# A change to a kernel

A Trainium2 kernel in Tile for eight cores. Each change is traced through the code before it is run; then its result is given, and at the end why.

## The inputs

From the reference program:

~~~python
kernel_name = 'mk_sandwich_d2_jaxref_r8_121982'
~~~

The reference program's inputs, by name, type and shape, before any split over the cores:

~~~text
L0_attn_X: bfloat16 [2, 1024, 128]
L0_attn_W_qkv: bfloat16 [128, 3072]
L0_attn_W_out: bfloat16 [1024, 128]
L0_ffn_norm_weight: bfloat16 [128]
L0_ffn_router_w: bfloat16 [8, 128]
L0_ffn_sw1: bfloat16 [128, 512]
L0_ffn_sb1: bfloat16 [512]
L0_ffn_sw2: bfloat16 [512, 128]
L0_ffn_sb2: bfloat16 [128]
L0_ffn_ew1: bfloat16 [8, 128, 512]
L0_ffn_eb1: bfloat16 [8, 512]
L0_ffn_ew2: bfloat16 [8, 512, 128]
L0_ffn_eb2: bfloat16 [8, 128]
L1_attn_Wq: bfloat16 [2048, 128]
L1_attn_Wk: bfloat16 [2048, 128]
L1_attn_Wv: bfloat16 [2048, 128]
L1_attn_Wo: bfloat16 [128, 2048]
L1_attn_lambda_q1: bfloat16 [8, 128]
L1_attn_lambda_k1: bfloat16 [8, 128]
L1_attn_lambda_q2: bfloat16 [8, 128]
L1_attn_lambda_k2: bfloat16 [8, 128]
L1_attn_rms_scale: bfloat16 [256]
L1_ffn_w1_w: bfloat16 [512, 128]
L1_ffn_w1_s: bfloat16 [512]
L1_ffn_w2_w: bfloat16 [512, 128]
L1_ffn_w2_s: bfloat16 [512]
L1_ffn_h1_w: bfloat16 [512, 512]
L1_ffn_h1_s: bfloat16 [512]
L1_ffn_h2_w: bfloat16 [512, 512]
L1_ffn_h2_s: bfloat16 [512]
L1_ffn_w3_w: bfloat16 [128, 512]
L1_ffn_w3_s: bfloat16 [128]
~~~

## The kernel

This version passes the check below. Parts that the changes do not touch are left out, as marked.

~~~python
import math
import concourse.bass as bass
from concourse import mybir
from concourse.masks import make_identity
AF = mybir.ActivationFunctionType
ALU = mybir.AluOpType
AX = mybir.AxisListType.X
ENG = mybir.EngineType
BF, F16, F32, I32, U32 = (
    mybir.dt.bfloat16,
    mybir.dt.float16,
    mybir.dt.float32,
    mybir.dt.int32,
    mybir.dt.uint32,
# ... lines 15 to 32 left out
    return spec
class Clock:
    def __init__(self):
# ... lines 36 to 51 stand in the diff
            return 500.0 if n <= 64 else 150 + 1.1 * n
        n = max([n] + [i.free_size() for i in ins if not i.dtype == BF])
        return 70 + (1.05 if wide else 0.55) * n + 60 * sum(1 for i in ins if i.free_size() == 1)
    def see(self, e, name, a, kw):
        aps = [v for v in a if isinstance(v, bass.AP)]
        out = kw.get("out")
        if out is None:
# ... lines 59 to 61 left out
        ins = aps + [v for k, v in kw.items() if isinstance(v, bass.AP) and k not in ("out", "accum_out")]
        outs = [out] + ([kw["accum_out"]] if kw.get("accum_out") is not None else [])
# ... lines 64 to 78 left out
        self.mark = max(self.mark, end + lat)
# ... lines 80 to 87 left out
            return r
        return call
class Stream:
# ... lines 91 to 96 stand in the diff
    V, S, G, T = Engine(ck, "D", nc.vector), Engine(ck, "A", nc.scalar), Engine(ck, "G", nc.gpsimd), Engine(ck, "P", nc.tensor)
    out = outs[0]
    with (
        tc.tile_pool(name="cst", bufs=1) as cst,
        tc.tile_pool(name="ps", bufs=1, space=bass.MemoryType.PSUM) as ps,
    ):
        cur = {}
        bank = {}
        def free_at(tag):
            n = bank.get(tag, [None])[0]
            return max(ck.w.get(n, 0.0), ck.r.get(n, 0.0))
        def ptile(tag, shape, dt=F32):
            n = 2 if tag == "S" else 1
            t = ps.tile(shape, dt, name="ps" + tag, tag=tag, bufs=n)
            q = bank.setdefault(tag, [])
            if len(q) == n:
                ck.r[t[:].name] = free_at(tag)
                q.pop(0)
            q.append(t[:].name)
            return t
        def wk(shape, dt, name, **kw):
            return cur["wk"].tile(shape, dt, name=name, **kw)
# ... lines 119 to 131 left out
        G.memset(rows[:], 0.0)
# ... lines 133 to 179 left out
        id32 = cst.tile([128, 128], F32, name="id32")
        make_identity(nc, id32[:])
        ones32 = cst.tile([128, 128], F32, name="ones32")
# ... lines 183 to 187 left out
        mhalf = cst.tile([128, 8], F32, name="mhalf")
        G.memset(mhalf[:], -0.5)
        onesb = cst.tile([128, 1], BF, name="onesb")
# ... lines 191 to 195 left out
        for r in range(2):
            G.memset(cbt[r][:, 8:9], 1.0)
        idb = cst.tile([128, 128], BF, name="idb")
        idh = cst.tile([128, 128], F16, name="idh")
        V.tensor_copy(idb[:], id32[:])
        V.tensor_copy(idh[:], id32[:])
        ident = {F32: id32, BF: idb, F16: idh}
# ... lines 203 to 215 left out
        side_tags = ["A", "B"]
        timed = [False]
        slots = [False]
        def now():
            return ck.t["P"]
        def acq(*tags):
            while True:
                free = [t for t in tags if not held.get(t) and (not timed[0] or free_at(t) <= now() + 150)]
                if free:
                    t = min(free, key=free_at)
                    held[t] = True
                    return t
                yield POLL
        def rel(t):
            held[t] = False
        def run(g):
            while True:
                try:
                    next(g)
                except StopIteration as e:
                    return e.value
        side = []
        def add(gen, prio, low=False):
            side.append(Stream(gen, prio, low))
            side.sort(key=lambda x: x.prio)
        def pump(lo=-1, hi=99):
            for x in list(side):
                if not lo <= x.prio <= hi or x.gate > now() + 50 or ck.t["D"] > now() + (500 if x.low else 2500):
                    continue
                ck.mark = 0.0
                print("STEP %d %s"%(now(), x.gen.gi_code.co_name))
                try:
                    y = next(x.gen)
                except StopIteration:
                    side.remove(x)
# ... lines 251 to 259 stand in the diff
                return True
            return False
        def wait_for(cond):
            n = 0
            while not cond():
                if not pump():
                    ck.t["P"] += 50
                    n += 1
                    assert n < 20000, [(x.gen.gi_code.co_name, x.gate, now()) for x in side]
        def fill(end, slack, urgent=900):
            first = True
            while first or now() + 300 < end + slack:
                if pump():
                    first = False
                elif now() + 50 < end:
                    ck.t["P"] += 50
                else:
                    break
            while now() + 300 < end + urgent and pump(0, 1.5):
                pass
        def evac(dst, src):
            if timed[0] and not slots[0] and ck.t["A"] < ck.t["D"] + 100:
                S.copy(dst, src)
            else:
                V.tensor_copy(dst, src)
        def exchange(dst, src, pattern, kind):
            with tc.collective(replica_groups=GROUPS, shared_outs=[dst[:]], sems=1) as cc:
                (recv,) = cc.sems
                inc = cc.remote_dma_broadcast_einops(dst[:], src, remote_sem=recv, **{kind: pattern})
                cc.wait_inc(recv, inc, acquire=[dst[:]])
            ck.t["G"] = max(ck.t["G"], ck.w.get(src.name, 0.0)) + 300
            ck.w[dst[:].name] = ck.t["G"] + 3300
        def network(safe):
            D0 = F32 if safe else F16
            D1 = F32 if safe else BF
            sfx = "s" if safe else "f"
            NW = 514 if safe else 520
            def guard():
                sq = wk([128, 384], BF, "sq", bufs=1)
                acc = wk([128, 2], F32, "sqacc")
                S.activation(sq[:], W[:], AF.Square, accum_out=acc[:, 0:1])
                S.activation(sq[:, 0:128], Wo0[:], AF.Square, accum_out=acc[:, 1:2])
                pg = ptile("E", [128, 2, 128])
                for i in range(2):
                    T.matmul(pg[:, i, :], lhsT=W[:, i:384:3], rhs=W[:, i:384:3], start=True, stop=True)
                yield
                gr = wk([128, 2, 128], BF, "gr", bufs=1)
                V.tensor_tensor(out=gr[:], in0=pg[:], in1=bd[:].unsqueeze(1).to_broadcast([128, 2, 128]), op=ALU.mult)
                pf = ptile("B", [128, 2])
                T.matmul(pf[:], lhsT=ones32[:], rhs=acc[:], start=True, stop=True)
                pm = ptile("O", [128, 2, 128])
                T.matmul(pm[:, 0, :], lhsT=gr[:, 0, :], rhs=gr[:, 1, :], start=True, stop=True)
                T.matmul(pm[:, 1, :], lhsT=gr[:, 1, :], rhs=gr[:, 0, :], start=True, stop=True)
# ... lines 313 to 324 left out
                pt = ptile("B", [128, 2])
# ... lines 326 to 351 left out
            xc = [st([128, 128], F32, "xc", tag="xc%d" % b) for b in range(2)]
            mu = [st([128, 2], F32, "mu", tag="mu%d" % b) for b in range(2)]
# ... lines 354 to 360 left out
            def norm0(b, half, fast):
                sl = slice(4 * half, 4 * half + 4)
                cs = range(4 * half, 4 * half + 4)
                s6 = wk([128, 4, 6], F32, "s6")
                rs = wk([128, 4], F32, "rs0", bufs=2)
                ve = wk([128, 4], F32, "ve0")
# ... lines 367 to 386 left out
            def flip0(b, half, h, tag, eng):
                pt = ptile(tag, [128, 4, 128], D0)
# ... lines 389 to 448 left out
            def safe_probs(score, scale):
# ... lines 450 to 455 left out
                V.tensor_scalar(out=nm[:], in0=m[:], scalar1=-scale, scalar2=0.0, op0=ALU.mult, op1=ALU.add)
# ... lines 457 to 459 left out
                for n in range(2):
                    pt = ptile("A", [128, 4, 128])
                    for c in range(4):
                        T.transpose(pt[:, c, :], e[:, 4 * n + c, :], id32[:])
                    V.tensor_copy(pT[:, 4 * n : 4 * n + 4, :], pt[:])
                return pT
            snd, rcv = [None, None], [None, None]
            def send_tile(b):
                snd[b] = st([128, 8, 128], D0, "snd", tag="snds" if safe else "snd%d" % b)
            def normalize(Os):
                On = wk([128, 4, 128], D0, "On", tag="On" + sfx)
# ... lines 471 to 473 left out
                for j in range(2):
                    V.tensor_tensor(out=On[:, :, 64 * j : 64 * j + 64], in0=Os[j][:, :, 0:64], in1=rl[:, j, :].unsqueeze(2).to_broadcast([128, 4, 64]), op=ALU.mult)
                return On
            def post0(b, qh, On):
                t = yield from acq(*side_tags)
                pt = ptile(t, [128, 4, 128], D0)
                for g in range(4):
                    T.transpose(pt[:, g, :], On[:, g, :], ident[D0][:])
                OT = wk([128, 4, 128], D0, "OT", tag="OT" + sfx)
                V.tensor_copy(OT[:], pt[:])
                rel(t)
                yield
                t = yield from acq(*side_tags)
                po = ptile(t, [128, 4, 128])
                for g in range(4):
                    T.matmul(po[:, g, :], lhsT=OT[:, g, :], rhs=Wod[:], start=True, stop=True)
                if qh == 0:
                    send_tile(b)
                V.tensor_copy(snd[b][:, 4 * qh : 4 * qh + 4, :], po[:])
                rel(t)
                if qh == 1:
                    rcv[b] = st([128, 8, 128], D0, "rcv", tag="rcvs" if safe else "rcv%d" % b)
                    exchange(rcv[b], snd[b][:], "R p S f -> S p R f", "rearrange")
            def l0_safe(b):
                for qh in range(2):
                    Os = [ptile("OE"[j], [128, 4, 65]) for j in range(2)]
                    for j in range(2):
                        hs = slice(64 * j, 64 * j + 64)
                        for g in range(4):
                            pT = safe_probs(lambda s, n: T.matmul(s[:, n, :], lhsT=QT[b][hs, 4 * qh + g, :], rhs=KT[b][hs, 4 * n : 4 * n + 4, :], start=True, stop=True), SC0)
                            for c in range(8):
# ... lines 505 to 548 stand in the diff
            for b in range(2):
                src1[b] = st([128, 258], D1, "src1", tag="src1%d" % b)
# ... lines 551 to 566 stand in the diff
                V.tensor_scalar(out=nT[:], in0=pn[:], scalar1=vec[:, 36:37], scalar2=0.0, op0=ALU.mult, op1=ALU.add)
                rel(t)
# ... lines 569 to 575 stand in the diff
                    T.matmul(pl[:], lhsT=nT[:], rhs=vec[:, 37:45], start=True, stop=True)
                    z = wk([128, 8], F32, "z", tag="z%d" % b, bufs=1)
                    V.tensor_scalar(out=z[:], in0=pl[:], scalar1=-1.0, scalar2=80.0, op0=ALU.mult, op1=ALU.min)
                    rel(t)
# ... lines 580 to 589 left out
                    V.max_index(out=ix[:], in_max=mx[:], in_values=pr[:])
                    sm = wk([128, 1], F32, "sm", tag="sm%d" % b, bufs=1)
                    V.tensor_scalar(out=sm[:], in0=mx[:, 0:1], scalar1=mx[:, 1:2], scalar2=1e-6, op0=ALU.add, op1=ALU.add)
# ... lines 593 to 612 stand in the diff
                    yield from router()
                te = yield from acq(*reversed(side_tags))
# ... lines 615 to 621 stand in the diff
                    for c in range(4):
                        T.matmul(ph[:, c, :], lhsT=ew1[:, e, c * 128 : (c + 1) * 128], rhs=nTb[:], start=True, stop=e not in PE_BIAS)
                        if e in PE_BIAS:
                            T.matmul(ph[:, c, :], lhsT=rows[0:36, :], rhs=idb[0:36, 4 * e + c : 4 * e + c + 1].to_broadcast([36, 128]), start=False, stop=True)
                    hb = wk([128, 4, 128], BF, "hb", tag="hb%d" % (0 if not timed[0] else b), bufs=4)
                    if e in PE_BIAS and timed[0] and (not slots[0] or ck.t["A"] < ck.t["D"] - 1500):
                        S.activation(hb[:], ph[:], AF.Relu)
                    elif e in PE_BIAS:
                        V.tensor_scalar(out=hb[:], in0=ph[:], scalar1=0.0, scalar2=0.0, op0=ALU.max, op1=ALU.add)
                    else:
                        V.tensor_tensor(out=hb[:], in0=ph[:], in1=nb1[:, 4 * e : 4 * e + 4].unsqueeze(2).to_broadcast([128, 4, 128]), op=ALU.max)
                    hbs[e] = hb
                    rel(t)
                def w2(e):
                    for c in range(4):
                        T.matmul(eo[:, e % 4, :], lhsT=hbs[e][:, c, :], rhs=ew2[:, e, c, :], start=(c == 0), stop=(c == 3 and e < 8))
                    if e == 8:
                        T.matmul(eo[:, 0, :], lhsT=cT[:], rhs=cbias[:], start=False, stop=True)
                def fold(e):
                    na = wk([128, 128], F32, "facc", tag="facc%d" % b, bufs=3)
                    if e == 0:
                        V.tensor_scalar(out=na[:], in0=eo[:, 0, :], scalar1=cb[:, 0:1], scalar2=0.0, op0=ALU.mult, op1=ALU.add)
                    else:
                        V.scalar_tensor_tensor(out=na[:], in0=eo[:, e % 4, :], scalar=cb[:, e : e + 1], in1=acc[0][:], op0=ALU.mult, op1=ALU.add)
                    acc[0] = na
                done = [0]
                def folds(n):
# ... lines 649 to 687 stand in the diff
                for mq in range(4):
                    t = yield from acq(*side_tags)
                    pq = ptile(t, [128, 4, 128])
                    for i in range(4):
                        m = 4 * mq + i
                        T.matmul(pq[:, i, :], lhsT=com["t"][:, m // 2, (m % 2) * 128 : (m % 2) * 128 + 128], rhs=src1[b][:, 130:258], start=True, stop=True)
                    qt = st([128, 4, 128], D1, "q1", tag="q1%d%s" % (mq, "s" if safe else "%d" % b))
                    evac(qt[:], pq[:])
                    Q1[b][mq] = qt
                    rel(t)
# ... lines 698 to 703 left out
            def l1_exp(i, s):
                b, o, c = i // 16, i // 8 % 2, i % 8
                pt = cur["pp"].tile([128, 8, 128], BF, name="P", tag="P", bufs=20)
# ... lines 707 to 713 stand in the diff
                    tu = yield from (acq("O", "E") if slots[0] or safe else acq("O", "E", "A", "B"))
                    U = ptile(tu, [128, 2, 129])
                    for i in range(2):
                        if safe:
                            qm = Q1[b][h // 2][:, (2 * h + i) % 4, :]
                            pT = safe_probs(lambda s, n: [T.matmul(s[:, n, 128 * k : 128 * k + 128], lhsT=qm, rhs=ag[b][:, 4 * n + k, 130:258], start=True, stop=True) for k in range(4)], SC1)
                        for c in range(8):
# ... lines 721 to 782 stand in the diff
                yield
                ta = yield from acq(*side_tags)
# ... lines 785 to 791 left out
                V.scalar_tensor_tensor(out=gg[:], in0=th[:], scalar=1.0, in1=pa[:], op0=ALU.add, op1=ALU.mult)
                rel(ta)
                t = yield from acq(*side_tags)
# ... lines 795 to 798 left out
                hb = wk([128, 4, 128], BF, "hb1", tag="hb1%d" % b, bufs=1)
                V.scalar_tensor_tensor(out=hb[:], in0=gg[:], scalar=0.5, in1=pc[:], op0=ALU.mult, op1=ALU.mult)
                rel(t)
                return hb
            def ffn1_b(b, hb):
                for wT in (h1T, h2T):
                    t = yield from acq(*side_tags)
                    pa = ptile(t, [128, 4, 128])
                    for oc in range(4):
                        for ic in range(4):
                            T.matmul(pa[:, oc, :], lhsT=wT[:, ic, oc * 128 : (oc + 1) * 128], rhs=hb[:, ic, :], start=(ic == 0), stop=(ic == 3))
                    hb = wk([128, 4, 128], BF, "hb2", tag="hb2%d" % b)
                    S.activation(hb[:], pa[:], AF.Gelu)
                    rel(t)
                    yield
                t = yield from acq(*side_tags)
# ... lines 815 to 825 stand in the diff
                cs = st([128, NW], D1, "cs")
                if safe:
# ... lines 828 to 836 left out
                t = yield from acq(*side_tags)
                pw = ptile(t, [128, 2, 128], D1)
                for e in range(2):
                    T.transpose(pw[:, e, :], wo[:, e * 128 : (e + 1) * 128], ident[D1][:])
                rsc = wk([128, 2], F32, "rsc")
                V.tensor_scalar(out=rsc[:], in0=vec[:, 62:64], scalar1=1.0 - LAMBDA_INIT, scalar2=0.0, op0=ALU.mult, op1=ALU.add)
                woT = wk([128, 2, 128], D1, "woT", tag="woT" + sfx, bufs=1)
                V.tensor_tensor(out=woT[:], in0=pw[:], in1=rsc[:].unsqueeze(2).to_broadcast([128, 2, 128]), op=ALU.mult)
                rel(t)
                yield
                t = yield from acq(*side_tags)
# ... lines 848 to 856 left out
                V.tensor_tensor(out=ll[:], in0=vec[:, 64:68:2], in1=vec[:, 65:68:2], op=ALU.mult)
                if safe:
                    V.tensor_copy(cs[:, 0:256], pa[:, 0:2, :].rearrange("p a b -> p (a b)"))
                    G.memset(cs[:, 513:514], 0.0)
# ... lines 861 to 863 left out
                rel(t)
                yield
                t = yield from acq(*side_tags)
                pl = ptile(t, [128, 2])
                T.matmul(pl[:], lhsT=ones32[:], rhs=ll[:], start=True, stop=True)
                le = wk([128, 2], F32, "le")
                V.tensor_scalar(out=le[:], in0=pl[:], scalar1=38.0, scalar2=0.0, op0=ALU.min, op1=ALU.add)
                rel(t)
# ... lines 872 to 875 left out
                tail = cs[:, 512:514] if safe else cs[:, 512:516].bitcast(F32)
                V.tensor_scalar(out=tail[:, 0:1], in0=ex[:, 0:1], scalar1=ex[:, 1:2], scalar2=LAMBDA_INIT, op0=ALU.subtract, op1=ALU.add)
                if not safe:
                    t = yield from acq(*side_tags)
                    pn = ptile(t, [128, 2, 128])
# ... lines 881 to 899 left out
                    pt = ptile(t, [128, 2])
# ... lines 901 to 914 left out
                tails = com["t"][:, :, 512:514] if safe else com["t"][:, :, 512:516].bitcast(F32)
                V.tensor_copy(lam[:], tails[:, :, 0])
                com["lam"] = lam
                if not safe:
                    oks = wk([128, 8], F32, "oks")
                    V.tensor_copy(oks[:], tails[:, :, 1])
# ... lines 921 to 923 left out
                    t = yield from acq(*side_tags)
                    pt = ptile(t, [128, 2])
                    T.matmul(pt[0:1, 0:1], lhsT=om[:], rhs=ones32[:, 0:1], start=True, stop=True)
                    V.tensor_scalar(out=fi[:], in0=pt[0:1, 0:1], scalar1=127.5, scalar2=0.0, op0=ALU.is_lt, op1=ALU.add)
                    rel(t)
            def prep_vec():
                t = yield from acq(*side_tags)
                pv = ptile(t, [128, 128], BF)
                T.transpose(pv[:], rows[:], idb[:])
                V.tensor_copy(vec[:], pv[:, 0:68])
                V.tensor_copy(vecb[:], pv[:, 0:36])
                V.tensor_scalar(out=nb1[:], in0=vec[:, 0:36], scalar1=-1.0, scalar2=0.0, op0=ALU.mult, op1=ALU.add)
                rel(t)
                yield
            def prep_ffn0():
                z = wk([128, 36, 9], BF, "zb", bufs=1)
                G.memset(z[:], 0.0)
                es = [e for e in range(9) if e not in PE_BIAS]
                for e in es:
                    G.tensor_copy(z[:, 4 * e : 4 * e + 4, e], vecb[:, 4 * e : 4 * e + 4])
                yield ew2
                t = yield from acq(*side_tags)
                pb = ptile(t, [128, 128])
                for e in es:
                    for c in range(4):
                        T.matmul(pb[0:9, :], lhsT=z[:, 4 * e + c, :], rhs=ew2[:, e, c, :], start=(e == es[0] and c == 0), stop=(e == es[-1] and c == 3))
                V.tensor_tensor(out=cbias[:], in0=pb[0:9, :], in1=b2[:], op=ALU.add)
                rel(t)
                cbdone["done"] = True
                return
                yield
            def prep_ffn1():
                dg = cur["st"].tile([128, 17, 128], BF, name="dg")
                for k in range(0, 17, 4):
                    yield
                    n = min(4, 17 - k)
                    V.tensor_tensor(out=dg[:, k : k + n, :], in0=idb[:].unsqueeze(1).to_broadcast([128, n, 128]), in1=vec[:, 45 + k : 45 + k + n].unsqueeze(2).to_broadcast([128, n, 128]), op=ALU.mult)
                yield w3n
                jobs = []
                for n, k0, dst in ((w1n, 0, w1T), (w2n, 4, w2T)):
                    jobs.append(([n[:, c, :] for c in range(4)], [k0 + c for c in range(4)], dst[:].rearrange("p (a b) -> p a b", a=4)))
                for n, k0, dst in ((h1n, 8, h1T), (h2n, 12, h2T)):
                    for oc in range(4):
                        jobs.append(([n[:, oc, 128 * c : 128 * c + 128] for c in range(4)], [k0 + oc] * 4, dst[:, :, oc * 128 : (oc + 1) * 128]))
                jobs.append(([w3n[:, 128 * c : 128 * c + 128] for c in range(4)], [16] * 4, w3T[:]))
                for blocks, ks, dst in jobs:
                    t = yield from acq(*side_tags)
                    pt = ptile(t, [128, 4, 128])
                    for c in range(4):
# ... lines 973 to 979 stand in the diff
                for b in range(2):
                    run(head_late(b)) if b else (head(b), proj(b, 0, 1, QT[b], gam[:], "A", "v"), own(b))
                    l0_safe(b)
                    if b == 0:
                        run(prep_l1())
                    run(ffn0(b))
# ... lines 986 to 992 stand in the diff
            timed[0] = True
            for t, at in ((x[0], 2.6), (W, 2.8), (Wo0, 2.9), (x[1], 3.5), (rows, 10), (wq1, 17), (wk1, 17.5), (wv1, 18), (wo1, 18.5), (ew2, 24), (b2, 25), (ew1, 27), (w1n, 28), (w2n, 28), (h1n, 28), (h2n, 28), (w3n, 28.5)):
                ck.w[t[:].name] = at * 1000.0
            def prep():
                yield rows
                yield from prep_vec()
                add(prep_ffn1(), 9, True)
                add(prep_l1(), 3.5)
            def tail_q0():
                t = yield from acq(*side_tags)
                proj(0, 0, 1, QT[0], gam[:], t, "v")
                rel(t)
                yield
# ... lines 1006 to 1016 left out
            def l0_values(i):
# ... lines 1018 to 1023 left out
                ck.t["P"] += 109
                if c == 7:
                    return normalize(Os[0])
            def post(i, On):
                b, qh = i // 16, i // 8 % 2
                yield On
                yield from post0(b, qh, On)
# ... lines 1031 to 1056 stand in the diff
                head(0)
                add(tail_q0(), 2)
# ... lines 1059 to 1064 stand in the diff
                        vnext = 0
                    pt = cur["pp"].tile([128, 2, 512], BF, name="P", tag="P", bufs=20)
                    S.activation(pt[:], ss.pop(i)[:], AF.Exp, scale=SC0)
                    print("EST0", i, ck.t["A"]-900)
                    P[0][i] = pt
                    end = ck.t["A"]
                    while vnext < i and (vnext % 8 or vnext == 0 or vnext < i - 1):
                        On = l0_values(vnext)
                        if On is not None:
                            add(post(vnext, On), 0)
                        vnext += 1
                    if i == 5:
                        own(0)
# ... lines 1078 to 1089 stand in the diff
                wait_for(lambda: ag[0] is not None and com.get("lam") is not None)
                qd = [False, False]
                def queries(b):
                    yield from l1_q(b)
                    yield ag[b]
                    qd[b] = True
# ... lines 1096 to 1101 stand in the diff
                add(both(1), 4)
                for i in range(32):
                    b, o, c = i // 16, i // 8 % 2, i % 8
# ... lines 1105 to 1107 left out
                    print("EST1", i, ck.t["A"]-900)
                    end = ck.t["A"]
                    if c == 7:
                        add(values(b, o), 0)
                    if not asked and ag[1] is not None:
                        asked = True
                        add(queries(1), 1)
                    if i == 14:
                        while not qd[1]:
                            if not asked and ag[1] is not None:
                                asked = True
                                add(queries(1), 1)
                            wait_for(lambda: qd[1] or (not asked and ag[1] is not None))
                    pump(0, 0)
                    pump(0.5, 3.5)
                    pump(0.5, 3.5)
                    fill(end, 200, 0)
                    if i + 2 < 32:
# ... lines 1126 to 1134 stand in the diff
            tc.tile_pool(name="fpp", bufs=1) as cur["pp"],
        ):
            network(False)
        held.clear()
        v = nc.values_load(fi[0:1, 0:1], min_val=0, max_val=1)
        with tc.If(v != 0):
            with (
                tc.tile_pool(name="sst", bufs=1) as cur["st"],
                tc.tile_pool(name="swk", bufs=1) as cur["wk"],
            ):
                network(True)
~~~

## The check

Each version is built for the chip and then run in the instruction-level simulator with its race detector on. The run must end, and the outputs must be finite and agree with the reference within bounds. A version can fail by a data race, a semaphore race, a deadlock, NaN or inf, wrong values, a read of memory that it has not written, or a refusal by the build. The simulator fills memory that was never written with NaN and refuses most reads of bytes that still belong to an earlier tile. Tile gives a tile its slot at its first write; tiles of one tag take their slots in the order in which the code first writes them, while other ready work may be reordered; a deadlock over slots is found when the kernel is built. The race detector takes semaphore waits and drains, with what follows from them, as order. Queue order serves between TensorE's matmuls and transposes, except in the row-tile case below; on another engine it does not order a compute instruction's write after an earlier compute instruction's read, whatever the distance. It also counts as data races, when nothing orders them, two engines on one PSUM bank and 32-partition quadrant, reads included; two matmuls from different row tiles of one tiling mode into one bank and quadrant; and two Pool instructions in which different Q7 cores both read or both write the same 16 partitions, the cores being counted from each operand's start partition. A wait on an engine's compute instruction covers its earlier compute instructions. Most reads of SBUF or PSUM bytes last written under another tensor's name are refused, padding included.

## Change 1, to the kernel above

~~~diff
--- before.py
+++ after.py
@@ -36,16 +36,17 @@
         self.t = {"P": 0.0, "A": 0.0, "D": 0.0, "G": 0.0}
         self.w, self.r, self.by = {}, {}, {}
         self.mark = 0.0
+        self.rate = 1.95
     def cost(self, e, name, out, ins, kw):
         n = out.free_size()
         wide = out.dtype == F32 or any(str(i.space).endswith("PSUM") for i in ins)
         if e == "P":
             l = kw.get("lhsT", ins[0])
             if l.dtype == F32:
-                return 2.1 * n + 60
+                return 4.1 * n / self.rate + 60
             if l.shape[0] == 64:
                 return 186.0
-            return n / 1.95 + (11 if n == 65 else 2)
+            return n / self.rate + (11 if n == 65 else 2)
         if e == "A":
             return 60 + 0.83 * n
         if e == "G":
@@ -91,6 +92,7 @@
     def __init__(self, gen, prio, low=False):
         self.gen, self.prio, self.low, self.gate = gen, prio, low, 0.0
 POLL = "poll"
+GO = "go"
 def kernel(tc, ins, outs):
     nc = tc.nc
     ck = Clock()
@@ -251,9 +253,9 @@
                     return True
                 if y is None:
                     x.gate = ck.mark
-                elif y is POLL:
+                elif y is POLL or y is GO:
                     x.gate = 0.0
-                    if ck.mark == 0.0:
+                    if ck.mark == 0.0 and y is POLL:
                         continue
                 else:
                     x.gate = ck.w.get(y[:].name, 0.0)
@@ -505,44 +507,50 @@
                                 T.matmul(Os[j][:, g, :], lhsT=pT[:, c, :], rhs=Va[b][:, c, j, :], start=(c == 0), stop=(c == 7))
                     run(post0(b, qh, normalize(Os)))
             var = [None, None]
-            def advance(b, o, eps, dt, name):
-                s6 = wk([128, 6], F32, "as6", tag="as6%d" % b)
+            def advance(b, o, eps, dt, name, into=None):
+                def small(n, w=1):
+                    return wk([128, w], F32, n, tag="%s%d" % (n, b), bufs=2)
+                s6 = small("as6", 6)
                 V.bn_stats(s6[:], o)
+                mv = small("amv", 2)
+                V.bn_aggr(mv[:], s6[:])
+                ve = small("ave")
+                V.tensor_scalar(out=ve[:], in0=mv[:, 1:2], scalar1=1e-5, scalar2=0.0, op0=ALU.add, op1=ALU.add)
+                r = small("ar")
+                G.tensor_tensor(out=r[:], in0=ve[:], in1=mhalf[:, 0:1], op=ALU.pow)
+                last = eps is None
+                if last:
+                    d = wk([128, 128], F32, "ad", tag="ad%d" % b)
+                    V.tensor_scalar(out=d[:], in0=o, scalar1=mv[:, 0:1], scalar2=0.0, op0=ALU.subtract, op1=ALU.add)
+                    xm = wk([128, 128], F32, "axm", tag="axm%d" % b)
+                    V.tensor_scalar(out=xm[:], in0=xc[b][:], scalar1=mu[b][:, 0:1], scalar2=0.0, op0=ALU.add, op1=ALU.add)
+                    x4 = wk([128, 128], BF, name, tag="%s%d" % (name, b))
+                    V.scalar_tensor_tensor(out=x4[:], in0=d[:], scalar=r[:], in1=xm[:], op0=ALU.mult, op1=ALU.add)
+                    return x4
                 junk = wk([128, 128], F32, "junk", bufs=1)
-                cov = wk([128, 1], F32, "cov", tag="cov%d" % b)
+                cov = small("cov")
                 V.scalar_tensor_tensor(out=junk[:], in0=o, scalar=2.0 / 128.0, in1=xc[b][:], op0=ALU.mult, op1=ALU.mult, accum_out=cov[:])
-                mv = wk([128, 2], F32, "amv", tag="amv%d" % b)
-                V.bn_aggr(mv[:], s6[:])
-                ve = wk([128, 1], F32, "ave", tag="ave%d" % b)
-                V.tensor_scalar(out=ve[:], in0=mv[:, 1:2], scalar1=1e-5, scalar2=0.0, op0=ALU.add, op1=ALU.add)
-                r = wk([128, 1], F32, "ar", tag="ar%d" % b)
-                G.tensor_tensor(out=r[:], in0=ve[:], in1=mhalf[:, 0:1], op=ALU.pow)
-                yield
                 pv = mu[b][:, 1:2] if var[b] is None else var[b][:]
-                vpe = wk([128, 1], F32, "vpe", tag="vpe%d" % b)
-                V.tensor_scalar(out=vpe[:], in0=pv, scalar1=eps or 0.0, scalar2=0.0, op0=ALU.add, op1=ALU.add)
-                q = wk([128, 1], F32, "aq", tag="aq%d" % b)
+                vpe = small("vpe")
+                V.tensor_scalar(out=vpe[:], in0=pv, scalar1=eps, scalar2=0.0, op0=ALU.add, op1=ALU.add)
+                q = small("aq")
                 V.tensor_scalar(out=q[:], in0=mv[:, 1:2], scalar1=r[:], scalar2=cov[:], op0=ALU.mult, op1=ALU.add)
-                s = wk([128, 1], F32, "as", tag="as%d" % b)
-                if eps is not None:
-                    v2 = wk([128, 1], F32, "av2", tag="av2%d" % b)
-                    V.tensor_scalar(out=v2[:], in0=q[:], scalar1=r[:], scalar2=vpe[:], op0=ALU.mult, op1=ALU.add)
-                    G.tensor_tensor(out=s[:], in0=v2[:], in1=mhalf[:, 0:1], op=ALU.pow)
+                s = small("as")
+                v2 = small("av2")
+                V.tensor_scalar(out=v2[:], in0=q[:], scalar1=r[:], scalar2=vpe[:], op0=ALU.mult, op1=ALU.add)
+                G.tensor_tensor(out=s[:], in0=v2[:], in1=mhalf[:, 0:1], op=ALU.pow)
                 t = wk([128, 128], F32, "at", tag="at%d" % b)
                 V.tensor_scalar(out=t[:], in0=o, scalar1=mv[:, 0:1], scalar2=r[:], op0=ALU.subtract, op1=ALU.mult)
-                if eps is None:
-                    x4 = wk([128, 128], BF, name)
-                    V.scalar_tensor_tensor(out=x4[:], in0=t[:], scalar=mu[b][:, 0:1], in1=xc[b][:], op0=ALU.add, op1=ALU.add)
-                    return x4
                 xn = wk([128, 128], F32, "xn%d" % b, tag="xn%d" % b, bufs=2)
                 V.tensor_tensor(out=xn[:], in0=t[:], in1=xc[b][:], op=ALU.add)
                 xc[b] = xn
-                vn = wk([128, 1], F32, "vn%d" % b, tag="vn%d" % b, bufs=2)
+                vn = small("vn")
                 V.tensor_scalar(out=vn[:], in0=q[:], scalar1=r[:], scalar2=pv, op0=ALU.mult, op1=ALU.add)
                 var[b] = vn
-                yield
-                h = wk([128, 128], dt, name, tag=name + sfx)
-                V.tensor_scalar(out=h[:], in0=xn[:], scalar1=s[:], scalar2=0.0, op0=ALU.mult, op1=ALU.add)
+                h = into
+                if h is None:
+                    h = wk([128, 128], dt, name, tag=name + sfx)[:]
+                V.tensor_scalar(out=h, in0=xn[:], scalar1=s[:], scalar2=0.0, op0=ALU.mult, op1=ALU.add)
                 return h
             ag = [None, None]
             src1 = [None, None]
@@ -551,16 +559,18 @@
                 G.memset(src1[b][:, 128:130], 1.0)
             def ffn0(b):
                 yield rcv[b]
+                while b and timed[0] and not free1[0]:
+                    yield POLL
                 t = yield from acq(*side_tags)
                 pf = ptile(t, [128, 128])
                 for k in range(8):
                     T.matmul(pf[:], lhsT=ident[D0][:], rhs=rcv[b][:, k, :], start=(k == 0), stop=(k == 7))
-                n = yield from advance(b, pf[:], 1e-13, F32, "n0")
+                n = advance(b, pf[:], 1e-13, F32, "n0")
                 rel(t)
                 yield
                 t = yield from acq(*side_tags)
                 pn = ptile(t, [128, 128])
-                T.transpose(pn[:], n[:], id32[:])
+                T.transpose(pn[:], n, id32[:])
                 nTb = wk([128, 128], BF, "nTb", tag="nTb%d" % b, bufs=1)
                 V.tensor_scalar(out=nTb[:], in0=pn[:], scalar1=vec[:, 36:37], scalar2=0.0, op0=ALU.mult, op1=ALU.add)
                 nT = wk([128, 128], F32, "nT", tag="nT%d" % b, bufs=1)
@@ -569,7 +579,7 @@
                 yield
                 cb = cbt[b]
                 cT = wk([9, 128], F32, "cT", tag="cT%d" % b, bufs=1)
-                routed = [False]
+                routed, turned = [False], [False]
                 def router():
                     t = yield from acq(*side_tags)
                     pl = ptile(t, [128, 8])
@@ -593,20 +603,20 @@
                     ixf = wk([128, 2], F32, "ixf", tag="ixf%d" % b, bufs=1)
                     V.tensor_copy(ixf[:], ix[:, 0:2])
                     V.reciprocal(sm[:], sm[:])
-                    yield
                     ws = wk([128, 2], F32, "ws", tag="ws%d" % b, bufs=1)
                     V.tensor_scalar(out=ws[:], in0=mx[:, 0:2], scalar1=sm[:], scalar2=0.0, op0=ALU.mult, op1=ALU.add)
                     c2 = wk([128, 8], F32, "c2", tag="c2%d" % b, bufs=1)
                     V.tensor_scalar(out=c2[:], in0=iota[:], scalar1=ixf[:, 1:2], scalar2=ws[:, 1:2], op0=ALU.is_equal, op1=ALU.mult)
                     V.tensor_scalar(out=cb[:, 0:8], in0=iota[:], scalar1=ixf[:, 0:1], scalar2=ws[:, 0:1], op0=ALU.is_equal, op1=ALU.mult)
                     V.tensor_tensor(out=cb[:, 0:8], in0=cb[:, 0:8], in1=c2[:], op=ALU.add)
+                    routed[0] = True
                     yield
                     t = yield from acq(*side_tags)
                     pc = ptile(t, [128, 128])
                     T.transpose(pc[0:9, :], cb[:], id32[:])
                     V.tensor_copy(cT[:], pc[0:9, :])
                     rel(t)
-                    routed[0] = True
+                    turned[0] = True
                 if timed[0]:
                     add(router(), 0.9 + b)
                 else:
@@ -615,7 +625,7 @@
                 eo = ptile(te, [128, 4, 128])
                 hbs, acc = {}, [None]
                 def ready_cb():
-                    return routed[0] and (not timed[0] or "done" in cbdone)
+                    return turned[0] and (not timed[0] or "done" in cbdone)
                 def w1(e):
                     t = yield from acq(*side_tags)
                     ph = ptile(t, [128, 4, 128])
@@ -649,39 +659,41 @@
                     while routed[0] and done[0] < n:
                         fold(done[0])
                         done[0] += 1
+                def out(e):
+                    while done[0] <= e - 4:
+                        folds(e - 3)
+                        if done[0] <= e - 4:
+                            yield POLL
+                    yield hbs[e]
+                    if e == 8:
+                        while not ready_cb():
+                            yield POLL
+                    w2(e)
+                    folds(e)
                 for e in range(9):
-                    if e >= 4:
-                        while done[0] <= e - 5:
-                            folds(e - 4)
-                            if done[0] <= e - 5:
-                                yield POLL
                     yield from w1(e)
-                    if e >= 1:
-                        if e >= 2:
-                            yield hbs[e - 1]
-                        w2(e - 1)
-                    folds(e - 1)
-                yield hbs[8]
-                while done[0] < 5 or not ready_cb():
-                    folds(8)
-                    yield POLL
-                w2(8)
-                folds(8)
+                    if e >= 2:
+                        yield from out(e - 2)
+                    else:
+                        yield GO
+                for e in (7, 8):
+                    yield from out(e)
                 yield
                 folds(9)
                 rel(te)
-                h = yield from advance(b, acc[0][:], 1e-5, D1, "h2")
-                G.tensor_copy(src1[b][:, 0:128], h[:])
+                h = advance(b, acc[0][:], 1e-5, D1, "h2", src1[b][:, 0:128])
                 yield
                 t = yield from acq(*side_tags)
                 pt = ptile(t, [128, 128], D1)
-                T.transpose(pt[:], h[:], ident[D1][:])
+                T.transpose(pt[:], h, ident[D1][:])
                 V.tensor_copy(src1[b][:, 130:258], pt[:])
                 rel(t)
                 ag[b] = st([128, 8, 258], D1, "ag", tag="ags" if safe else "ag%d" % b)
                 exchange(ag[b], src1[b][:], "R p f -> S p R f", "repeat")
+                free1[0] = True
             Q1 = [[None] * 4, [None] * 4]
             cbdone = {}
+            free1 = [False]
             P = [{}, {}]
             com = {}
             def l1_q(b):
@@ -707,7 +719,7 @@
                 S.activation(pt[:].rearrange("p a b -> p (a b)"), s[:].rearrange("p a b -> p (a b)"), AF.Exp, scale=SC1)
                 P[b][o, c] = pt
             oacc = [None, None]
-            def l1_values(b, o):
+            def l1_values(b, o, done=None):
                 Un = wk([128, 4, 128], D1, "Un", tag="Un" + sfx)
                 for hh in range(4):
                     h = 4 * o + hh
@@ -721,62 +733,55 @@
                             l = pT[:, c, :] if safe else P[b][o, c][:, 2 * hh + i, :]
                             T.matmul(U[:, i, :], lhsT=l, rhs=ag[b][:, c, 0:129], start=(c == 0), stop=(c == 7))
                         if i == 0:
-                            yield
+                            yield GO
                     rl = wk([128, 2], F32, "rl1")
                     V.reciprocal(rl[:], U[:, :, 128])
                     u2 = wk([128, 128], F32, "u2")
                     V.tensor_scalar(out=u2[:], in0=U[:, 1, 0:128], scalar1=rl[:, 1:2], scalar2=com["lam"][:, h : h + 1], op0=ALU.mult, op1=ALU.mult)
                     V.scalar_tensor_tensor(out=Un[:, hh, :], in0=U[:, 0, 0:128], scalar=rl[:, 0:1], in1=u2[:], op0=ALU.mult, op1=ALU.subtract)
                     rel(tu)
-                    yield
+                    if hh % 2 and done is not None:
+                        done(Un, hh // 2)
+                    if hh < 3:
+                        yield GO
                 return Un
-            def l1_project(b, o, Un):
+            def l1_project(b, o, Un, p):
                 cm = com["t"]
                 t = yield from acq(*side_tags)
-                pt = ptile(t, [128, 4, 128], D1)
-                for hh in range(4):
-                    T.transpose(pt[:, hh, :], Un[:, hh, :], ident[D1][:])
-                UT = wk([128, 4, 128], D1, "UT", tag="UT" + sfx)
+                pt = ptile(t, [128, 2, 128], D1)
+                for k in range(2):
+                    T.transpose(pt[:, k, :], Un[:, 2 * p + k, :], ident[D1][:])
+                UT = wk([128, 2, 128], D1, "UT", tag="UT" + sfx)
                 V.tensor_copy(UT[:], pt[:])
                 rel(t)
                 yield
                 t = yield from acq(*side_tags)
-                pg = ptile(t, [128, 4, 128])
-                for hh in range(4):
-                    T.matmul(pg[:, hh, :], lhsT=cm[:, 4 * o + hh, 256:384], rhs=UT[:, hh, :], start=True, stop=True)
-                TU = wk([128, 4, 128], D1, "TU", tag="TU" + sfx)
-                V.tensor_tensor(out=TU[:], in0=pg[:], in1=UT[:], op=ALU.mult)
-                rel(t)
-                yield
-                t = yield from acq(*side_tags)
-                pm = ptile(t, [128, 4])
-                one = ones32[:, 0:1] if safe else onesb[:]
-                for hh in range(4):
-                    T.matmul(pm[:, hh : hh + 1], lhsT=TU[:, hh, :], rhs=one, start=True, stop=True)
-                ms = wk([128, 4], F32, "ms")
-                V.tensor_scalar(out=ms[:], in0=pm[:], scalar1=1.0 / 256.0, scalar2=1e-5, op0=ALU.mult, op1=ALU.add)
-                rel(t)
-                rr = wk([128, 4], F32, "rr")
-                G.tensor_tensor(out=rr[:], in0=ms[:], in1=mhalf[:, 0:4], op=ALU.pow)
-                t = yield from acq(*side_tags)
-                pb = ptile(t, [128, 4, 128])
-                for hh in range(4):
-                    T.matmul(pb[:, hh, :], lhsT=UT[:, hh, :], rhs=cm[:, 4 * o + hh, 384:512], start=True, stop=True)
-                yield
-                for hh in range(4):
+                pg = ptile(t, [128, 2, 256])
+                for k in range(2):
+                    T.matmul(pg[:, k, :], lhsT=UT[:, k, :], rhs=cm[:, 4 * o + 2 * p + k, 256:512], start=True, stop=True)
+                ms = wk([128, 2], F32, "ms")
+                tu = wk([128, 128], F32, "junk2", bufs=1)
+                for k in range(2):
+                    V.scalar_tensor_tensor(out=tu[:], in0=pg[:, k, 0:128], scalar=1.0 / 256.0, in1=Un[:, 2 * p + k, :], op0=ALU.mult, op1=ALU.mult, accum_out=ms[:, k : k + 1])
+                me = wk([128, 2], F32, "me")
+                V.tensor_scalar(out=me[:], in0=ms[:], scalar1=1e-5, scalar2=0.0, op0=ALU.add, op1=ALU.add)
+                rr = wk([128, 2], F32, "rr")
+                G.tensor_tensor(out=rr[:], in0=me[:], in1=mhalf[:, 0:2], op=ALU.pow)
+                yield
+                for k in range(2):
                     na = wk([128, 128], F32, "oacc%d" % b, tag="oacc%d" % b, bufs=2)
                     if oacc[b] is None:
-                        V.tensor_scalar(out=na[:], in0=pb[:, hh, :], scalar1=rr[:, hh : hh + 1], scalar2=0.0, op0=ALU.mult, op1=ALU.add)
+                        V.tensor_scalar(out=na[:], in0=pg[:, k, 128:256], scalar1=rr[:, k : k + 1], scalar2=0.0, op0=ALU.mult, op1=ALU.add)
                     else:
-                        V.scalar_tensor_tensor(out=na[:], in0=pb[:, hh, :], scalar=rr[:, hh : hh + 1], in1=oacc[b][:], op0=ALU.mult, op1=ALU.add)
+                        V.scalar_tensor_tensor(out=na[:], in0=pg[:, k, 128:256], scalar=rr[:, k : k + 1], in1=oacc[b][:], op0=ALU.mult, op1=ALU.add)
                     oacc[b] = na
                 rel(t)
             def ffn1_a(b):
-                h3 = yield from advance(b, oacc[b][:], 1e-5, BF, "h3")
+                h3 = advance(b, oacc[b][:], 1e-5, BF, "h3")
                 yield
                 t = yield from acq(*side_tags)
                 pt = ptile(t, [128, 128], BF)
-                T.transpose(pt[:], h3[:], idb[:])
+                T.transpose(pt[:], h3, idb[:])
                 h3T = wk([128, 128], BF, "h3T")
                 V.tensor_copy(h3T[:], pt[:])
                 rel(t)
@@ -815,11 +820,11 @@
                 po = ptile(t, [128, 128])
                 for ic in range(4):
                     T.matmul(po[:], lhsT=hb[:, ic, :], rhs=w3T[:, ic, :], start=(ic == 0), stop=(ic == 3))
-                x4 = yield from advance(b, po[:], None, BF, "x4")
+                x4 = advance(b, po[:], None, BF, "x4")
                 rel(t)
                 return x4
             def finish(b, x4):
-                fin = wk([128, 8, 128], BF, "fin", bufs=1)
+                fin = wk([128, 8, 128], BF, "fin", tag="fin%d" % (0 if safe else b), bufs=1)
                 exchange(fin, x4[:], "R p f -> S p R f", "repeat")
                 nc.sync.dma_start(out=out[b].rearrange("(r p) f -> p r f", p=128), in_=fin[:])
             def prep_l1():
@@ -973,7 +978,7 @@
                         T.matmul(pt[:, c, :], lhsT=blocks[c], rhs=dg[:, ks[c], :], start=True, stop=True)
                     evac(dst, pt[:])
                     rel(t)
-                    yield
+                    yield GO
             if safe:
                 timed[0] = False
                 side_tags[:] = ["A", "B", "E", "O"]
@@ -986,7 +991,8 @@
                     run(l1_q(b))
                     for o in range(2):
                         Un = run(l1_values(b, o))
-                        run(l1_project(b, o, Un))
+                        for p in range(2):
+                            run(l1_project(b, o, Un, p))
                     x4 = run(ffn1_b(b, run(ffn1_a(b))))
                     finish(b, x4)
                 return
@@ -1031,26 +1037,25 @@
                 if qh == 1:
                     add(ffn0(b), 1 + b)
             oct_done = [0]
-            left = [2, 2]
+            left = [4, 4]
             blocks = [0]
             tails = [0]
-            def project(b, o, Un):
+            def project(b, o, Un, p):
                 yield Un
-                yield from l1_project(b, o, Un)
+                yield from l1_project(b, o, Un, p)
                 left[b] -= 1
             def values(b, o):
-                Un = yield from l1_values(b, o)
+                yield from l1_values(b, o, lambda Un, p: add(project(b, o, Un, p), 1))
                 oct_done[0] += 1
-                add(project(b, o, Un), 1)
             def both(b):
                 while left[b]:
                     yield POLL
+                while b and not exps_done[0]:
+                    yield POLL
                 hb = yield from ffn1_a(b)
-                tails[0] += 1
-                while tails[0] < 2 or not exps_done[0]:
+                while not exps_done[0]:
                     yield POLL
-                print("ESTT", b, now())
-                fins[b] = yield from ffn1_b(b, hb)
+                finish(b, (yield from ffn1_b(b, hb)))
             fins = [None, None]
             exps_done = [False]
             with tc.manual_schedule(engines={ENG.PE, ENG.Activation, ENG.DVE}):
@@ -1059,6 +1064,7 @@
                 add(prep(), 3)
                 own0 = [False]
                 slots[0] = True
+                ck.rate = 1.95
                 ss = {0: l0_scores(0), 1: l0_scores(1)}
                 for i in range(32):
                     if i == 0:
@@ -1078,12 +1084,14 @@
                     if i == 14:
                         wait_for(lambda: ready1[0])
                     if i == 16:
-                        add(prep_ffn0(), 4)
+                        add(prep_ffn0(), 8)
                     fill(end, 500)
                     if i + 2 < 32:
                         ss[i + 2] = l0_scores(i + 2)
+                    pump(0, 1.5)
                 On = l0_values(31)
                 slots[0] = False
+                ck.rate = 1.3
                 add(post(31, On), 0)
                 side_tags[:] = ["A", "O", "E", "B"]
                 P[0].clear()
@@ -1096,6 +1104,7 @@
                 add(queries(0), 0)
                 wait_for(lambda: qd[0])
                 slots[0] = True
+                ck.rate = 1.95
                 ss = {0: l1_scores(0), 1: l1_scores(1)}
                 asked = False
                 add(both(0), 4)
@@ -1126,9 +1135,8 @@
                         ss[i + 2] = l1_scores(i + 2)
                 exps_done[0] = True
                 slots[0] = False
+                ck.rate = 1.3
                 wait_for(lambda: not side)
-                for b in range(2):
-                    finish(b, fins[b])
         with (
             tc.tile_pool(name="fst", bufs=1) as cur["st"],
             tc.tile_pool(name="fwk", bufs=2) as cur["wk"],
~~~

### Trace

1. Hunks in order.
 - `Clock`: `self.rate`, new TensorE costs.
 - `GO`: a second yield token, handled in `pump`.
 - `advance`: plain function, `small` tags with `bufs=2`, `into`, a separate last path (`ad`, `axm`, `x4` per b).
 - `ffn0`: gate `free1`, `turned` beside `routed`, loop rewritten around `out(e)`; touches `hb`, `eo`, `cb`, `cT`, `src1`.
 - `l1_values`: callback `done` per pair of heads.
 - `l1_project`: pairs, one PSUM tile `pg` [128, 2, 256], `junk2`, `me`.
 - `ffn1_a`, `ffn1_b`, `finish`: callers of `advance`; `fin` tag per b.
 - `prep_ffn1` yields `GO`; the safe path projects two pairs; `left`, `values`, `both` change; `prep_ffn0` priority 8, an extra `pump(0, 1.5)`, `ck.rate` settings, and `finish` moves into `both`.

2. Clock and token. `self.rate = 1.95` is set in `__init__`, before any engine wrapper exists. `elif y is POLL or y is GO` zeroes the gate, and only POLL with `ck.mark == 0.0` continues. Does the string "go" reach `y[:].name`? No, the branch catches it. `run` ignores what is yielded. These lines alter only the emission order, and with it the engine or bank that `evac`, `w1` and `acq` choose by the clock.

3. `advance` without yields. Callers: `n = advance(...)`, `h = advance(...)`, `h3 = advance(...)`, `x4 = advance(...)`; none keeps `yield from`. Normal return is an AP: `h = wk(...)[:]` or `into`, and the transposes take `n`, `h`, `h3` bare. The last path returns a tile, and `finish` uses `x4[:]`. Types agree.

4. Values in `advance`. Old last step: t = (o − mean)·r, then t + mu + xc. New: `d` = o − mean, `xm` = xc + mu, `x4` = d·r + xm. Same sum. `ve` and `r` come before `eps is None`, so r is written before `scalar=r[:]`. `bn_stats` fills `s6` before `bn_aggr`. The DVE waits for the Pool pow through Tile's semaphores; the Pool operand `mhalf` is SBUF.

5. Does `vn` outlive its slots? Calls per b: n0 writes vn slot 0; h2 reads slot 0 as `pv` and writes slot 1; h3 reads slot 1 and writes slot 0, whose readers (h2) were emitted earlier. The last call returns before `vn`. `xn`, also two slots, follows the same three steps. Tag strings "as60", "as0", "at0", "ave0", "av20" are distinct.

6. `into=src1[b][:, 0:128]`. src1 has dtype D1, as `h2` had. Written under its own name by DVE, columns 128:130 by the printed `G.memset`, 130:258 by the copy after the transpose. `exchange(ag[b], src1[b][:], ...)` thus reads 258 written columns. The transpose reads `h` in D1 with `ident[D1]` into a D1 PSUM tile. No gap is found.

7. `free1`. It is bound in `network` before any `ffn0` starts, since the run lines stand later. ffn0(1) polls with no bank held, after `yield rcv[b]`. ffn0(0) sets it right after its exchange. In the safe path `timed[0]` is False. Can ffn0(0) depend on ffn0(1)? It needs its router and `cbdone`, which `prep_ffn0` supplies; that one, at priority 8, is still reached by the unrestricted `pump()` in `fill` and `wait_for`. No circle.

8. Expert loop by hand. e=0: w1(0), GO. e=1: w1(1), GO. e=2: w1(2), then out(0): `done <= -4` false, w2(0), folds(0). e=5: w1(5), out(3): done ≤ −1 false. e=6: out(4): done must exceed 0, so fold(0) precedes w2(4), which rewrites `eo[:, 0]`. e=8: w1(8), out(6): done ≥ 3. Then out(7), out(8): done ≥ 5, so fold(4) precedes w2(8) into `eo[:, 0]`. `folds(e)` stops at fold(e−1), always after its w2.

9. `hb` has `bufs=4`. Before w1(e), w2(e−3) has been emitted, so at most three are live, and w1(4) reuses the slot of hb 0, read in w2(0) at e=2. No slot cycle.

10. PSUM groups in `eo`: each expert's four matmuls run before the next start, and the expert-8 group stays open only until the `cT` matmul straight after. A `first_mm` matmul clears bits, not data, across the bank, as the Trainium skill's PSUM page states, so finished slices keep their sums for the folds. Folds and w2 on one bank are put in order by Tile's bank tracking.

11. `routed` moves before the transpose of `cb`. Folds need only `cb[:, e:e+1]`; columns 0:8 are written by the line above and column 8 by the printed memset. w2(8) reads `cT`; `ready_cb` now tests `turned`, set after `V.tensor_copy(cT[:], pc[0:9, :])`. Closed by that line. The function named `out` is local to `ffn0`; `finish` still sees the DRAM tensor.

12. `l1_project` arithmetic. Old: pg = GᵀUᵀ per head, times UT, summed over partitions by a ones matmul: the quadratic form per query. New: `pg[:, k, 0:128]` = U·G with queries on partitions, times `Un`, summed along the free dim by `accum_out`, with 1/256 folded in; then +1e-5 and pow. The transposed form gives the same scalar. Columns 384:512 give the old `pb`. Head index `4 * o + 2 * p + k` covers 0..7.

13. Legality: `pg` takes 2·256·4 = 2048 bytes, one bank; each matmul has 256 columns and is a complete group on disjoint columns. The DVE op has one PSUM input and one SBUF input; `junk2` and `ms` are F32. `mhalf[:, 0:2]` fits in [128, 8]. The k=1 write of `junk2` follows k=0 under Tile's dependency tracking.

14. Slots for `Un` (two in the fast pool). `done(Un, 0)` fires after hh=1 and the pair reads columns 0:2 only, already written. Now DVE also reads `Un` in the second project step. Could the third octet's write of `Un` be emitted before the first's last read? The octets start at i = 7, 15, 23, 31; the first's projections have about sixteen trips at priority 1, with `pump(0.5, 3.5)` twice per trip, before the third begins. A cycle would need those streams starved; no printed line starves them.

15. `UT` and `rr`, two slots: p=0 and p=1 of one octet fill both. The next octet's pair comes about eight exps later, and older streams stand first in the stable sort. A bank is held across the second yield, but no second is sought while it is held, so banks cannot lock.

16. `left = [4, 4]` matches two octets by two pairs. Interleaved pairs share `oacc`, but each pair's two updates run in one step, so the chain of two slots stays linear.

17. `finish` inside `both`. `exchange` was already issued from streams in this region. Both cores' orders are equal, as one program is traced. Tags `fin0`, `fin1` keep the two receives apart; in the safe path both use `fin0`, and Tile orders the second after the first's store. Removed waits (`tails`, the final loop) served only emission: `wait_for(lambda: not side)` still runs both streams to the end.

18. Space: additions are some KiB (`ad`, `axm`, `fin1`), against `TU`, half of `UT` and `h2` removed. The total depends on lines left out and cannot be formed.

19. Weighing. No certain fault was met. The riskiest new access is the DVE read of `Un[:, 2 * p + k, :]` in a projection emitted while `l1_values` still writes the other heads; `if hh % 2 and done is not None` closes it, since both columns of the pair precede the callback. What remains is a slot cycle on `Un` or `UT` under an unlucky emission order, or SBUF space. The forecast is a pass.

Verdict before the run: it passes the check (chance of passing: 80 in 100).

### Result

The version read memory that it had not written, or went out of bounds.

~~~text
concourse.bass_interp.WorkerFailure: Worker process crashed during simulation: 1 (exit code 1), 2 (exit code 1), 3 (exit code 1), 4 (exit code 1), 5 (exit code 1), 6 (exit code 1), 7 (exit code 1), 8 (exit code 1)
Worker 1 raised RuntimeError: Attempt to read data for sbuf tensor h2T_196 (id: 43) accessed memory that's uninitialized
(The other workers' errors are in this exception's `raised`, and on stderr.)
~~~

## Trying a fix

Worker 1 reads SBUF tensor `h2T_196` before it is written; the 43 is that tensor's id. `ffn1_b` reads `h2T` in its second pass. Its only printed writer is `evac(dst, pt[:])` in `prep_ffn1`, a low stream at priority 9, with `h2T` in jobs seven to ten of eleven. `both(0)` stands at priority 4 and `pump` serves it first. The change removed `tails[0] < 2`, which had held `ffn1_b` until both blocks had finished `ffn1_a`, so `both(0)` now goes on once `exps_done` is set, with jobs still unemitted. Tile's dependency tracking gives a read no dependency on a writer emitted later. A repair must make readers wait for the last job. A flag tested before `ffn1_a` also covers `h1T`, `w3T` and, likely, `w1T` and `w2T`, and restores no coupling of blocks.

~~~diff
--- before.py
+++ after.py
@@ -695,4 +695,5 @@
             cbdone = {}
             free1 = [False]
+            wready = [False]
             P = [{}, {}]
             com = {}
@@ -980,4 +981,5 @@
                     rel(t)
                     yield GO
+                wready[0] = True
             if safe:
                 timed[0] = False
@@ -1052,4 +1054,6 @@
                     yield POLL
                 while b and not exps_done[0]:
+                    yield POLL
+                while not wready[0]:
                     yield POLL
                 hb = yield from ffn1_a(b)
~~~

The flag is set only after all eleven jobs have been emitted, so every read of the prepared weights follows its writer. The poll holds no bank, and a polling stream lets `pump` go on to priority 9, so `wait_for(lambda: not side)` can finish the preparation. The safe path calls neither `both` nor this gate. Both blocks' `ffn1_a` may now run close together, and a slot cycle or a value fault that the first failure hid remains possible. Chance of passing: 77 in 100.

The patched version passed the check.

The run confirms that `h2T` is written before it is read once `both` polls `wready`; the patched version was not run on a chip. It cures the fault. The poll also holds back `ffn1_a`, whose need of `w1T` and `w2T` is a guess at left-out lines. The message does not name the block, so that `both(0)` made the read is read off the code. "must make readers wait for the last job" is too wide: the readers of `h2T` need ten of the eleven, and the printed read of `w3T` in `ffn1_b` needs the last.

## Why change 1 failed

The deciding rule comes from Tile's dependency tracking: a read is ordered only behind writes traced before it, so in a hand-driven scheduler emission order decides. No printed flag tied the weight preparation to `ffn1_b` before the change either; there the order held by the timing of waits, gates and priorities. The new `GO` yields may have played a part: they zero the gate of streams that stand ahead of 9, but `prep_ffn1` also yields `GO`, which works the other way; no run shows their effect. A chip would be harmed: by the code, the matmuls would take stale SBUF bytes as weights (not run).

The trace in hindsight. Step 17 went wrong: "Removed waits (`tails`, the final loop) served only emission". Under Tile emission order is the dependency order, so a wait serving only emission may be all that puts a write before a read. Step 2's "These lines alter only the emission order" closed on the same assumption. No step listed which stream writes `h1T`, `h2T`, `w3T`; step 14 asked about starved streams only for `Un`. The printed code has flags such as `ready1`, `qd` and `cbdone` for other streams, and none for these weights; the patched version adds `wready`. `wait_for(lambda: not side)`, which step 17 cited, only ensures that all streams end, not that the preparation ends before `ffn1_b`.

Step 17 also says "Both cores' orders"; there are eight cores. Step 1 lists `finish` among the callers of `advance`, which it is not. Step 19 called the read of `Un` the riskiest new access; the riskier ones were the weight reads in `ffn1_b`, and its forecast of a pass was wrong. The recounted expert loop (steps 8 and 9) and the quadratic form (step 12) hold. Step 19 named slot cycles on `Un` or `UT` and SBUF space only as remaining risks, and the patched version met neither in the check.

To carry over. When a change to a hand-driven stream scheduler alters yields, priorities or removes a wait, list for each consumer stream the stream that writes its operands. Where the code's own order does not already emit those writes first, require a flag or wait that does.
